# A change to a kernel

A Trainium2 kernel in raw Bass. Each change is traced through the code before it is run; then its result is given, and at the end why.

## The inputs

From the reference program:

~~~python
kernel_name = 'mk_vit_tower_d4_tok_img1024_r4_58a3f1'
~~~

The reference program's inputs, by name, type and shape:

~~~text
x: float32 [16, 3, 96, 96]
L0_tok_W: float32 [256, 768]
L0_tok_b: float32 [256]
L0_attn_A: float32 [256, 256]
L0_attn_B: float32 [256, 256]
L0_attn_C: float32 [256, 256]
L0_attn_gamma: float32 [256]
L0_attn_beta: float32 [256]
L0_ffn_rms_w: float32 [256]
L0_ffn_gate_w: float32 [8, 256]
L0_ffn_W1: float32 [8, 256, 1024]
L0_ffn_b1: float32 [8, 1024]
L0_ffn_W2: float32 [8, 1024, 256]
L0_ffn_b2: float32 [8, 256]
L1_attn_W_in: float32 [256, 512]
L1_attn_W_x: float32 [256, 288]
L1_attn_W_dt: float32 [256, 256]
L1_attn_b_dt: float32 [256]
L1_attn_A_log: float32 [256, 16]
L1_attn_D_param: float32 [256]
L1_attn_W_out: float32 [256, 256]
L1_attn_ln_g: float32 [256]
L1_attn_ln_b: float32 [256]
L1_ffn_gate_W: float32 [256, 4]
L1_ffn_gate_b: float32 [4]
L1_ffn_W1: float32 [4, 256, 256]
L1_ffn_b1: float32 [4, 256]
L1_ffn_g1: float32 [4, 256]
L1_ffn_be1: float32 [4, 256]
L1_ffn_W2: float32 [4, 256, 256]
L1_ffn_b2: float32 [4, 256]
L1_ffn_g2: float32 [4, 256]
L1_ffn_be2: float32 [4, 256]
L2_attn_w_up: float32 [1024, 256]
L2_attn_b_up: float32 [1024]
L2_attn_conv_w: float32 [512, 1, 4]
L2_attn_conv_b: float32 [512]
L2_attn_skip: float32 [512]
L2_attn_w_f: float32 [128, 4, 4]
L2_attn_w_i: float32 [128, 4, 4]
L2_attn_w_h: float32 [128, 4, 4]
L2_attn_w_down: float32 [256, 512]
L2_attn_b_down: float32 [256]
L2_ffn_gate_w: float32 [8, 256]
L2_ffn_w1: float32 [8, 256, 704]
L2_ffn_w2: float32 [8, 704, 256]
L2_ffn_w3: float32 [8, 256, 704]
L2_ffn_sw1: float32 [256, 384]
L2_ffn_sw2: float32 [384, 256]
L2_ffn_sw3: float32 [256, 384]
L3_attn_nu_log: float32 [128]
L3_attn_theta_log: float32 [128]
L3_attn_gamma_log: float32 [128]
L3_attn_B_re: float32 [128, 256]
L3_attn_B_im: float32 [128, 256]
L3_attn_C_re: float32 [256, 128]
L3_attn_C_im: float32 [256, 128]
L3_attn_D: float32 [256, 256]
L3_ffn_sg: float32 [704, 256]
L3_ffn_su: float32 [704, 256]
L3_ffn_sd: float32 [256, 704]
L3_ffn_rg: float32 [7, 704, 256]
L3_ffn_ru: float32 [7, 704, 256]
L3_ffn_rd: float32 [7, 256, 704]
L3_ffn_wr: float32 [7, 256]
L3_ffn_rb: float32 [7]
~~~

## The kernel

This version passes the check below. Parts that the changes do not touch are left out, as marked.

~~~python
from contextlib import ExitStack
import numpy as np
import concourse.bass as bass
from concourse import mybir
F32 = mybir.dt.float32
BF16 = mybir.dt.bfloat16
I32 = mybir.dt.int32
U32 = mybir.dt.uint32
ALU = mybir.AluOpType
ACT = mybir.ActivationFunctionType
AX = mybir.AxisListType
NB, L = 16, 36
T = NB * L
D = 256
KD = D // 128
TT = 96
NT = T // TT
TH = T // 2
# ... lines 19 to 22 left out
NS = 16
# ... lines 24 to 47 left out
for _name, _w in [("rms_w", KD), ("b_dt", KD), ("D_param", KD), ("A_log", KD * NS), ("g1", E1 * KD),
# ... lines 49 to 63 left out
def tower(nc, patches, w_tok, w_rnn, w_moe0, b2_moe0, w_in, w_x, w_dt, w_out, w_l1, be2_l1, w_up, w_gates, w_down,
# ... lines 65 to 67 left out
    with ctx:
# ... lines 69 to 71 left out
        def sem(name):
            if name not in sems:
                sems[name] = ctx.enter_context(nc.semaphore(name))
            return sems[name]
        PS = ctx.enter_context(nc.psum_tensor("PS", [128, 8, 512], F32))
        def CM(d, h):
            return PS[:, 2 * h + d, 0:TH]
# ... lines 79 to 85 left out
        ident = sb("ident", [128, 128])
# ... lines 87 to 98 left out
        wx_s = sb("wx_s", [128, KD, D + 2 * NS])
# ... lines 100 to 120 left out
        def take(*shape):
            nonlocal o
            o += int(np.prod(shape))
            return part(o - int(np.prod(shape)), *shape)
        def part(at, *shape):
            n = int(np.prod(shape))
            assert at + n <= ARENA, (at + n, ARENA)
            names = "abc"[:len(shape)]
            if len(shape) == 1:
                return arena[:, at:at + n]
            return arena[:, at:at + n].rearrange(f"p ({' '.join(names)}) -> p {' '.join(names)}",
                                                 **dict(zip(names, shape)))
# ... lines 133 to 137 left out
        y_s = [take(D) for _ in range(2)]
        sact = take(2, TH)
        shid = take(2, TH)
        Yg = take(2, NT * D)
        assert o <= ARENA, o
        wsh = sb("wsh", [128, sum(HLEN["ffn2"])])
        msk = sb("msk", [TT, 2, E, NT])
        mks = sb("mks", [TT, E, NT])
        cnt = sb("cnt", [TT, E, NT])
        pre = sb("pre", [TT, E, NT])
        posf = sb("posf", [TT, 2, E, NT])
        pos = sb("pos", [TT, 2, NT])
        posu = sb("posu", [TT, 2, NT], U32)
        nblk = sb("nblk", [TT, 3, E])
        wgt = sb("wgt", [TT, 2, NT])
        eid_f = sb("eid_f", [1, MAXB, E])
        eid_s = sb("eid_s", [1, MAXB])
        eid = sb("eid", [1, MAXB], I32)
        iob = sb("iob", [1, MAXB], I32)
        iobf = sb("iobf", [1, MAXB])
        zrow = sb("zrow", [128, D])
        patch_s = part(0, PATCH_K, T)
        wtok_s = part(PATCH_K * T, PATCH_K, D)
        HN = part(PATCH_K * (T + D), KD, T)
        o_ = PATCH_K * (T + D) + KD * T
        A_p = part(o_, 3 * KD * D // 2).bitcast(BF16).rearrange("p (i k d) -> p i k d", i=3, k=KD)
        A_rest = part(o_ + 3 * KD * D // 2, KD, D)
        h_p = part(o_ + 5 * KD * D // 2, 3 * KD * NB // 2).bitcast(BF16).rearrange("p (i k b l) -> p i k b l", i=3, k=KD, l=1)
        h_rest = part(o_ + 5 * KD * D // 2 + 3 * KD * NB // 2, KD, NB)
# ... lines 167 to 173 stand in the diff
        bcB = part(14 * U1, 4, T)
        bcC = part(16 * U1, 4, T)
        bc_s = part(18 * U1, T)
        A_s = part(18 * U1 + T, KD, NS)
        diagD = part(18 * U1 + T + KD * NS, KD, 128)
        n1 = part(0, NT, D)
        n1T = part(NT * D, KD, T)
        eu = part(NT * D + KD * T, 2, NT, D)
        r1, nmr1, r2, nmr2 = (sb(n, [TT, NT]) for n in ("r1", "nmr1", "r2", "nmr2"))
        U2 = KI * T
        wup_s = part(0, KD, 2 * INNER)
        wg_s = part(2 * 2 * INNER, 3, KI, 128)
        wdn_s = part(2 * 2 * INNER + 3 * KI * 128, KI, D)
        o2 = 2 * 2 * INNER + 3 * KI * 128 + KI * D
        xm = part(o2, KI, T)
        zz = part(o2 + U2, KI, T)
        ac = part(o2 + 2 * U2, KI, T)
        df = part(o2 + 3 * U2, KI, T)
        hsig = part(o2 + 4 * U2, KI, T)
        fi = part(o2 + 5 * U2, KI, 2, T)
        cosT, sinT, ncosg, cosg, sing = (sb(n, [128, L]) for n in ("cosT", "sinT", "nsinT", "cosg", "sing"))
        nsinT = ncosg
        lam = sb("lam", [128, T])
        lru_c = sb("lru_c", [128, 12])
        lt = [part(i * T, T) for i in range(10)]
        block = ctx.enter_context(nc.Block())
        STAGE = {"ffn0": 0, "ffn2": 1, "ffn3": 2}
        BLK0, USE0 = {}, {}
        n_, u_ = 0, [0, 0]
# ... lines 203 to 209 left out
        def over_blocks(eng, nb, emit):
            emit(0, 0, 0)
            with eng.Fori(0, (nb - 1) // 2) as i:
# ... lines 213 to 218 left out
        def inner(x):
            return x.rearrange("p (b l) -> p b l", l=L)[:, :, 1:L]
# ... lines 221 to 223 left out
        def _(sp):
# ... lines 225 to 229 left out
            load(ident[:, :], ident_in, "const")
# ... lines 231 to 249 left out
            def expert_blocks(name, w):
                s = STAGE[name]
                nb, at = NBLK[name], BLK0[name]
                def expert_of(b):
                    return sp.value_load(eid[0:1, bass.ds(b, 1)], min_val=0, max_val=NEXP[name] - 1)
                def half(e, p, x):
                    o_ = sum(HLEN[name][:x])
                    n_ = HLEN[name][x]
                    src = w[bass.ds(e, 1), :, o_:o_ + n_].rearrange("e p n -> (e p) n")
                    sp.dma_start(wbuf[p][:, o_:o_ + n_], src).then_inc(sem(f"w{p}{x}"), 16)
                def rows_in(b, p):
                    sp.dma_start(xslot[p], x_slots[bass.ds(SB * b, SB), :]).then_inc(sem(f"x{p}"), 16)
                def rows_out(b, p):
                    sp.wait_ge(sem("y_sb"), b + (at + 1 + 2))
                    sp.dma_start(y_slots[bass.ds(SB * b, SB), :], y_s[p]).then_inc(sem(f"y{p}"), 16)
# ... lines 265 to 287 left out
            sp.dma_start(bc_scratch, bc_s[0:2 * NS, :]).then_inc(sem("bc_stored"), 16)
            sp.wait_ge(sem("bc_stored"), 16)
            for n in range(4):
                sp.dma_start(bcB[:, n], bc_scratch[n:n + 1, :].to_broadcast([128, T])).then_inc(sem(f"B{n}"), 16)
                sp.dma_start(bcC[:, n], bc_scratch[NS + n:NS + n + 1, :].to_broadcast([128, T]))\
                    .then_inc(sem(f"C{n}"), 16)
            with sp.Fori(1, NS // 4) as i:
                for n in range(4):
                    sp.wait_ge(sem("dbx_done"), 4 * i + (n - 3))
                    sp.dma_start(bcB[:, n], bc_scratch[bass.ds(4 * i + n, 1), :].to_broadcast([128, T]))\
                        .then_inc(sem(f"B{n}"), 16)
                    sp.wait_ge(sem("hc_done"), 4 * i + (n - 1))
                    sp.dma_start(bcC[:, n], bc_scratch[bass.ds(4 * i + (NS + n), 1), :].to_broadcast([128, T]))\
# ... lines 301 to 314 left out
        def _(pe):
            def mm(out_, l, r, start=True, stop=True):
                return nc.tensor.matmul(out_, l, r, start=start, stop=stop, skip_group_check=True)
            def transpose_x(name):
                s = SUB[name]
                for j in range(NT):
                    pe.wait_ge(sem("xh_ready"), NT * s + j + 1)
                    for d in range(KD):
                        o_ = PS[:, 2 * (j // 3) + d, TT * (j % 3):TT * (j % 3 + 1)]
                        last = nc.tensor.transpose(o_, XH[:, j, 128 * d:128 * (d + 1)], ident[0:TT, 0:TT])
                    if j % 3 == 2:
                        last.then_inc(sem("xt_psum"), 1)
            def gate_logits(name):
                s = SUB[name]
                pe.wait_ge(sem("xt_ready"), 2 * s + 2)
                for j in range(NT):
                    for k in range(KD):
                        last = mm(PS[0:TT, 3, E * j:E * (j + 1)], XT[:, k, TT * j:TT * (j + 1)],
                                  gatew[:, GATES[name], k, :], k == 0, k == KD - 1)
                last.then_inc(sem("logits"), 1)
            def ranks(name):
                pe.wait_ge(sem("masks"), STAGE[name] + 1)
                mv_ = mks[:, :, :].rearrange("p e j -> p (e j)")
                mm(PS[0:TT, 3, 64:64 + E * NT], tri[:, 0, :], mv_)
                mm(PS[0:TT, 3, 128:128 + E * NT], tri[:, 1, :], mv_).then_inc(sem("ranks"), 1)
            def routed(name):
# ... lines 341 to 343 left out
                def x_transposes(b, hb, p):
                    pe.wait_ge(sem(f"x{p}"), 16 * hb + 16 * (USE0[name][p] + 1))
                    for d in range(KD):
                        last = nc.tensor.transpose(PS[:, 6 + p, SB * d:SB * (d + 1)], xslot[p][:, 128 * d:128 * (d + 1)],
                                                   ident[:, :])
                    last.then_inc(sem("xt_t"), 1)
                def up(b, hb, p, x):
# ... lines 351 to 360 left out
                    for v_, at_, f in parts_:
                        for k in range(KD):
                            o_ = k * nv * hu + f
                            last = mm(PS[:, 2 * x + v_, at_:at_ + SB], w_[:, o_:o_ + 128], xbT[p][:, k, :],
                                      k == 0, k == KD - 1)
                    last.then_inc(sem("upd"), 1)
                def down(b, p, x):
# ... lines 368 to 372 left out
                    for c in range(n_c):
                        rows_ = min(128, HU[name][x] - 128 * c)
                        last = mm(PS[:, 4 + p, 0:D], hid_b[x][0:rows_, SB * c:SB * (c + 1)],
# ... lines 376 to 387 left out
                with pe.Fori(0, (nb - 2) // 2) as i:
# ... lines 389 to 394 left out
            def residual_tiles(n_acc, halves):
                for j in range(3 * halves[0], 3 * halves[-1] + 3):
                    if j % 3 == 0:
                        pe.wait_ge(sem("yt_ready"), 2 * (n_acc - 1) + 1 + j // 3)
                    for d in range(KD):
                        last = nc.tensor.transpose(PS[0:TT, 4 + j // 2, (j % 2) * D + 128 * d:(j % 2) * D + 128 * (d + 1)],
                                                   YT[:, d, tsl(j)], ident[:, :])
                    last.then_inc(sem("tm_ready"), 1)
            def shared(name, widths, halves=(0, 1)):
# ... lines 404 to 406 left out
                def up(h, c):
# ... lines 408 to 410 left out
                    for v_ in range(2):
                        for k in range(KD):
                            o_ = (v_ * KD + k) * f + 128 * c
                            last = mm(PS[:, 4 + 2 * (i % 2) + v_, 0:TH], wsh[:, o_:o_ + 128], XT[:, k, hsl(h)],
                                      k == 0, k == KD - 1)
                    last.then_inc(sem("sup"), 1)
                def down(h, c):
# ... lines 418 to 421 left out
                    for d in range(KD):
                        o_ = 2 * KD * f + D * c + 128 * d
                        last = mm(PS[:, d, 0:TH], wsh[0:widths[c], o_:o_ + 128], shid[0:widths[c], i % 2, :],
# ... lines 425 to 433 left out
            def token_products(name, tiles_of, n_k, rhs, pre=None):
                s = SUB[name]
                for j in range(NT):
                    for k in range(n_k):
                        last = mm(TM(j), tiles_of(k, j), rhs(k), k == 0, k == n_k - 1)
                    last.then_inc(sem("tm_ready"), 1)
            def products_by_block(n_k, wait_for, tiles_of, rhs):
                for k in range(n_k):
                    wait_for(k)
                    for j in range(NT):
                        last = mm(TM(j), tiles_of(k, j), rhs(k), k == 0 and j % 2 == 0, k == n_k - 1)
                        if k == n_k - 1:
                            last.then_inc(sem("tm_ready"), 1)
            def tsl(j):
                return slice(TT * j, TT * (j + 1))
            def hsl(h):
                return slice(TH * h, TH * (h + 1))
# ... lines 451 to 456 left out
            for m in range(KD):
                for lh in range(2):
                    for k in range(KD):
                        xv = XT[:, k, :].rearrange("p (b l) -> p l b", l=L)[:, 18 * lh:18 * (lh + 1), :]
                        last = mm(PS[:, 4 + 2 * lh + m, 0:TH], wrnn_s[:, 1, k, 128 * m:128 * (m + 1)], xv, k == 0, False)
            last.then_inc(sem("rnn_x"), 1)
            HNv = HN[:, :, :].rearrange("p k (b l) -> p k b l", l=L)
            def rnn_step(lh, at, t):
                for i, (what, parts_of_a) in enumerate((("rnn_h", 3), ("rnn_h2", 2), ("rnn_h3", 1))):
                    pe.wait_ge(sem(what), t)
                    for a_ in range(parts_of_a):
                        for m in range(KD):
                            for k in range(KD):
                                last = mm(PS[:, 4 + 2 * lh + m, bass.ds(at, NB)], A_p[:, a_, k, 128 * m:128 * (m + 1)],
# ... lines 471 to 473 left out
            with pe.Fori(1, 18) as t:
                rnn_step(0, t * NB, t).then_inc(sem("rnn_z"), 1)
            with pe.Fori(18, 36) as t:
                rnn_step(1, t * NB - 18 * NB, t).then_inc(sem("rnn_z"), 1)
            pe.wait_ge(sem("rnn_h"), L)
# ... lines 479 to 483 left out
            for j in range(NT):
                last = nc.tensor.transpose(PS[0:E, j // 3, TT * (j % 3):TT * (j % 3 + 1)], comb[:, j, :],
                                           ident[0:TT, 0:TT])
            last.then_inc(sem("combT_psum"), 1)
            pe.wait_ge(sem("combT_ready"), 1)
            for j in range(NT):
                mm(TM(j), combT[:, tsl(j)], b20_s[:, :]).then_inc(sem("tm_ready"), 1)
            pe.wait_ge(sem("side_added"), 1)
            routed("ffn0")
            transpose_x("attn1")
            pe.wait_ge(sem("ld_l1a"), 64)
            pe.wait_ge(sem("xt_ready"), 2 * SUB["attn1"] + 2)
            for m in range(2 * KD):
                for h in range(2):
                    for k in range(KD):
                        last = mm(PS[:, 4 + 2 * (m % 2) + h, 0:TH], win_s[:, k, 128 * m:128 * (m + 1)], XT[:, k, hsl(h)],
                                  k == 0, k == KD - 1)
                last.then_inc(sem("xz_psum"), 1)
                if m == 1:
                    pe.wait_ge(sem("xz_read"), 2)
            for h in range(2):
                for k in range(KD):
                    last = mm(PS[0:2 * NS, h, 0:TH], wx_s[:, k, D:D + 2 * NS], xs[:, k, hsl(h)], k == 0, k == KD - 1)
            last.then_inc(sem("bc_psum"), 1)
            pe.wait_ge(sem("xz_read"), 4)
            for m in range(KD):
                for h in range(2):
                    for k in range(KD):
                        last = mm(PS[:, 4 + 2 * h + m, 0:TH], wx_s[:, k, 128 * m:128 * (m + 1)], xs[:, k, hsl(h)],
                                  k == 0, k == KD - 1)
            last.then_inc(sem("dr_psum"), 1)
            pe.wait_ge(sem("dr_ready"), 2)
            for m in range(KD):
                for h in range(2):
                    for k in range(KD):
                        last = mm(PS[:, 4 + 2 * h + m, 0:TH], wdt_s[:, k, 128 * m:128 * (m + 1)], dr[:, k, hsl(h)],
                                  k == 0, k == KD - 1)
# ... lines 521 to 536 stand in the diff
            transpose_x("ffn1")
            gate_logits("ffn1")
            def first_products(e):
                for q in range(NT // 2):
                    if e:
                        pe.wait_ge(sem("e1_n1"), 3 * (e - 1) + q + 1)
                    for j in (2 * q, 2 * q + 1):
                        z = PS[0:TT, q, (j % 2) * D:(j % 2 + 1) * D]
                        mm(z, ones3[:, :], bias_p[:, e * D:(e + 1) * D], True, False)
                        for k in range(KD):
                            last = mm(z, XT[:, k, tsl(j)], wl1_s[:, 0, e, k, :], False, k == KD - 1)
                    last.then_inc(sem("e1_z1"), 1)
            def n1_transposes(e):
                for q in range(NT // 2):
                    i = 3 * e + q
                    pe.wait_ge(sem("e1_n1"), i + 1)
                    if i >= 2:
                        pe.wait_ge(sem("e1_h"), i - 1)
                    for d in range(KD):
                        for j in (2 * q, 2 * q + 1):
                            last = nc.tensor.transpose(PS[:, 3 + 4 * (i % 2), (2 * d + j % 2) * TT:(2 * d + j % 2 + 1) * TT],
                                                       n1[0:TT, j, 128 * d:128 * (d + 1)], ident[0:TT, 0:TT])
                    last.then_inc(sem("e1_t"), 1)
            def second_products(e):
                for q in range(NT // 2):
                    pe.wait_ge(sem("e1_h"), 3 * e + q + 1)
                    if e:
                        pe.wait_ge(sem("e1_u"), 3 * (e - 1) + q + 1)
                    for j in (2 * q, 2 * q + 1):
                        z = PS[0:TT, 4 + q, (j % 2) * D:(j % 2 + 1) * D]
                        mm(z, ones3[:, :], bias_p[:, (E1 + e) * D:(E1 + e + 1) * D], True, False)
                        for k in range(KD):
                            last = mm(z, n1T[:, k, tsl(j)], wl1_s[:, 1, e, k, :], False, k == KD - 1)
                    last.then_inc(sem("e1_z2"), 1)
            def second_shifts():
                pe.wait_ge(sem("comb_ready"), GATES["ffn1"] + 1)
                for j in range(NT):
                    last = nc.tensor.transpose(PS[0:E, 3 + 4 * (j // 3), TT * (j % 3):TT * (j % 3 + 1)], comb[:, j, :],
                                               ident[0:TT, 0:TT])
                last.then_inc(sem("combT_psum"), 1)
                pe.wait_ge(sem("combT_ready"), GATES["ffn1"] + 1)
                for j in range(NT):
                    mm(TM(j), combT[:, tsl(j)], be2_s[:, :]).then_inc(sem("tm_ready"), 1)
# ... lines 580 to 595 left out
            for m in range(2 * KI):
                if m >= 4:
                    pe.wait_ge(sem("up_read"), m - 3)
                for h in range(2):
                    for k in range(KD):
                        last = mm(PS[:, 2 * (m % 4) + h, 0:TH], wup_s[:, k, 128 * m:128 * (m + 1)], XT[:, k, hsl(h)],
# ... lines 602 to 604 left out
            for m in range(KI):
                pe.wait_ge(sem("ac_ready"), m + 1)
                for g in (2, 0, 1):
                    if m >= 1:
                        pe.wait_ge(sem("hidden_read" if g == 2 else "gates_read"), m)
                    for h in range(2):
                        last = mm(PS[:, 2 * g + h, 0:TH], wg_s[:, g, m, :], ac[:, m, hsl(h)])
# ... lines 612 to 624 left out
            for v in range(2):
                for h in range(2):
                    for k in range(KD):
                        last = mm(PS[:, 4 + 2 * v + h, 0:TH], wlru_s[:, v, 128 * k:128 * (k + 1)], XT[:, k, hsl(h)],
# ... lines 629 to 631 left out
            for j in range(NT):
                mm(TM(j), lt[8][:, tsl(j)], wlru_s[:, 2, :], True, False)
                mm(TM(j), lt[9][:, tsl(j)], wlru_s[:, 3, :], False, False)
                for k in range(KD):
                    last = mm(TM(j), XT[:, k, tsl(j)], wlruD_s[:, k, :], False, k == KD - 1)
# ... lines 637 to 647 left out
        def _(act):
# ... lines 649 to 654 left out
            def xt_copy(name, scale=None, norms=1):
                square_root(norms)
                s = SUB[name]
                for h in range(2):
                    act.wait_ge(sem("xt_psum"), 2 * s + h + 1)
                    if scale is None:
                        nc.scalar.activation(XT[:, :, TH * h:TH * (h + 1)], PS[:, 2 * h:2 * h + 2, 0:TH], ACT.Copy)\
                            .then_inc(sem("xt_ready"), 1)
                    else:
                        for d in range(KD):
                            last = nc.scalar.activation(XT[:, d, TH * h:TH * (h + 1)], CM(d, h), ACT.Copy,
                                                        scale=col(scale, d))
                        last.then_inc(sem("xt_ready"), 1)
            def gate_exp(name, with_comb):
                g = GATES[name]
                act.wait_ge(sem("gate_shifted"), g + 1)
                nc.scalar.activation(ge[:, :, :], gl[:, :, :], ACT.Exp).then_inc(sem("gate_exp"), 1)
                if with_comb:
                    act.wait_ge(sem("combT_psum"), g + 1)
                    nc.scalar.activation(combT[:, :].rearrange("p (h t) -> p h t", h=2), PS[0:E, 0:2, 0:TH], ACT.Copy)\
                        .then_inc(sem("combT_ready"), 1)
            def routed(name):
                at, nb = BLK0[name], NBLK[name]
                two_in = name != "ffn0"
                def x_copy(b, p):
# ... lines 680 to 683 left out
                    else:
                        for d in range(KD):
                            last = nc.scalar.activation(xbT[p][:, d, :], PS[:, 6 + p, SB * d:SB * (d + 1)], ACT.Copy,
                                                        scale=col("rms_w", d))
# ... lines 688 to 712 left out
                with act.Fori(0, (nb - 2) // 2) as i:
# ... lines 714 to 719 left out
            def shared(name, steps, halves=(0, 1)):
                for i in range(SHN[name] + steps * halves[0], SHN[name] + steps * (halves[-1] + 1)):
# ... lines 722 to 724 left out
                    nc.scalar.activation(sact[:, i % 2, :], PS[:, 4 + 2 * (i % 2), 0:TH], ACT.Silu).then_inc(sem("ssilu"), 1)
                    if (i - SHN[name]) % steps == steps - 1:
                        h = (i - SHN[name]) // steps
                        act.wait_ge(sem("sdown"), i + 1)
                        nc.scalar.activation(YT[:, :, TH * h:TH * (h + 1)], PS[:, 0:2, 0:TH], ACT.Copy)\
                            .then_inc(sem("yt_ready"), 1)
            act.wait_ge(sem("ld_const"), 16 * 6)
            nc.scalar.activation(lru_c[:, 0:1], col("nu"), ACT.Exp).then_inc(sem("lru_a"), 1)
            nc.scalar.activation(lru_c[:, 2:3], col("theta"), ACT.Exp).then_inc(sem("lru_a"), 1)
            nc.scalar.activation(lru_c[:, 3:4], col("gamma"), ACT.Exp).then_inc(sem("lru_a"), 1)
            act.wait_ge(sem("lru_a"), 3)
            nc.scalar.activation(lru_c[:, 1:2], lru_c[:, 0:1], ACT.Exp, scale=-1.0).then_inc(sem("lru_b"), 1)
            xt_copy("attn0")
            HNv = HN[:, :, :].rearrange("p k (b l) -> p k b l", l=L)
# ... lines 739 to 741 left out
            with act.Fori(1, 18) as t:
                act.wait_ge(sem("rnn_z"), t)
                act.wait_ge(sem("rnn_x"), 1)
                nc.scalar.activation(h_p[:, 0], PS[:, 4:6, bass.ds(t * NB, NB)], ACT.Tanh).then_inc(sem("rnn_h1"), 1)
                nc.scalar.activation(HNv[:, :, :, bass.ds(t, 1)], PS[:, 4:6, bass.ds(t * NB, NB)], ACT.Tanh)\
                    .then_inc(sem("rnn_h"), 1)
            with act.Fori(18, 36) as t:
                act.wait_ge(sem("rnn_z"), t)
                act.wait_ge(sem("rnn_x"), 1)
                nc.scalar.activation(h_p[:, 0], PS[:, 6:8, bass.ds(t * NB - 18 * NB, NB)], ACT.Tanh).then_inc(sem("rnn_h1"), 1)
                nc.scalar.activation(HNv[:, :, :, bass.ds(t, 1)], PS[:, 6:8, bass.ds(t * NB - 18 * NB, NB)], ACT.Tanh)\
# ... lines 753 to 757 left out
            gate_exp("ffn0", True)
            act.sem_inc(sem("y_sb"), 2)
            act.sem_inc(sem("y0"), 16)
            act.sem_inc(sem("y1"), 16)
            routed("ffn0")
            xt_copy("attn1")
            for m in range(4):
                act.wait_ge(sem("xz_psum"), m + 1)
                b = 4 + 2 * (m % 2)
                dst = xs[:, m, :] if m < 2 else zs[:, m - 2, :]
                nc.scalar.activation(dst.rearrange("p (h t) -> p h t", h=2), PS[:, b:b + 2, 0:TH],
                                     ACT.Copy if m < 2 else ACT.Silu).then_inc(sem("xz_read"), 1)
            act.wait_ge(sem("bc_psum"), 1)
            for h in range(2):
                nc.scalar.activation(bc_s[0:2 * NS, TH * h:TH * (h + 1)], PS[0:2 * NS, h, 0:TH], ACT.Copy)\
                    .then_inc(sem("bc_rows"), 1)
            act.wait_ge(sem("dr_psum"), 1)
            for h in range(2):
                nc.scalar.activation(dr[:, :, TH * h:TH * (h + 1)], PS[:, 4 + 2 * h:6 + 2 * h, 0:TH], ACT.Copy)\
                    .then_inc(sem("dr_ready"), 1)
            act.wait_ge(sem("dt_psum"), 1)
            for m in range(KD):
                nc.scalar.activation(hs_[:, 1, m].rearrange("p (h t) -> p h t", h=2), PS[:, 4 + m:8:2, 0:TH], ACT.Abs,
                                     bias=col("b_dt", m)).then_inc(sem("dt_abs"), 1)
            act.wait_ge(sem("dt_abs"), KD)
            nc.scalar.activation(hs_[:, 0], hs_[:, 1], ACT.Exp, scale=-1.0).then_inc(sem("dt_e"), 1)
            act.wait_ge(sem("dt_u"), 1)
            nc.scalar.activation(dBx[:, 1], dBx[:, 0], ACT.Ln).then_inc(sem("dt_ln"), 1)
            nc.scalar.activation(A_s[:, :, :], colv[:, COL["A_log"]:COL["A_log"] + KD * NS]
                                 .rearrange("p (k n) -> p k n", k=KD), ACT.Exp).then_inc(sem("A_exp"), 1)
            act.wait_ge(sem("A_ready"), 1)
            act.wait_ge(sem("delta_ready"), 1)
            with act.Fori(0, NS // 2) as i:
                for n in range(2):
                    act.wait_ge(sem("scan_done"), 2 * i + (n + 1))
                    for d in range(KD):
                        act.wait_ge(sem("delta_ready"), 1)
                        last = nc.scalar.activation(inner(dA[:, n, d, :]), inner(dl[:, d, :]), ACT.Exp,
                                                    scale=A_s[:, d, bass.ds(2 * i + n, 1)])
                    last.then_inc(sem("dA_ready"), 1)
            xt_copy("ffn1", norms=2)
            gate_exp("ffn1", False)
            act.wait_ge(sem("combT_psum"), GATES["ffn1"] + 1)
            nc.scalar.activation(combT[:, :].rearrange("p (h t) -> p h t", h=2), PS[0:E, 3:8:4, 0:TH], ACT.Copy)\
                .then_inc(sem("combT_ready"), 1)
            for e in range(E1 + 1):
                if e < E1:
                    square_root()
                    act.wait_ge(sem("e1_r1"), e + 1)
                    for j in range(NT):
                        if e:
                            act.wait_ge(sem("e1_t"), 3 * e)
                        ins = nc.scalar.activation(n1[0:TT, j, :], PS[0:TT, j // 2, (j % 2) * D:(j % 2 + 1) * D],
                                                   ACT.Identity, bias=nmr1[:, j:j + 1], scale=r1[:, j:j + 1])
                        if j % 2:
                            ins.then_inc(sem("e1_n1"), 1)
                    for q in range(NT // 2):
                        i = 3 * e + q
                        act.wait_ge(sem("e1_t"), i + 1)
                        if e:
                            act.wait_ge(sem("e1_z2"), 3 * e)
                        for d in range(KD):
                            last = nc.scalar.activation(n1T[:, d, 2 * TT * q:2 * TT * (q + 1)],
                                                        PS[:, 3 + 4 * (i % 2), 2 * TT * d:2 * TT * (d + 1)], ACT.Relu,
                                                        bias=col("be1", e * KD + d), scale=col("g1", e * KD + d))
                        last.then_inc(sem("e1_h"), 1)
                if e:
                    f = e - 1
                    square_root()
                    act.wait_ge(sem("e1_r2"), f + 1)
                    for j in range(NT):
                        if f >= 2:
                            act.wait_ge(sem("e1_add"), 3 * (f - 2) + j // 2 + 1)
                        ins = nc.scalar.activation(eu[0:TT, f % 2, j, :], PS[0:TT, 4 + j // 2, (j % 2) * D:(j % 2 + 1) * D],
                                                   ACT.Identity, bias=nmr2[:, j:j + 1], scale=r2[:, j:j + 1])
# ... lines 833 to 835 left out
            for m in range(2 * KI):
# ... lines 837 to 839 left out
                nc.scalar.activation(dst.rearrange("p (h t) -> p h t", h=2), PS[:, b:b + 2, 0:TH],
# ... lines 841 to 846 left out
            for m in range(KI):
                act.wait_ge(sem("gates_psum"), m + 1)
                nc.scalar.activation(two(df[:, m, :]), PS[:, 4:6, 0:TH], ACT.Copy).then_inc(sem("hidden_read"), 1)
                for g in range(2):
                    nc.scalar.activation(two(fi[:, m, g]), PS[:, 2 * g:2 * g + 2, 0:TH], ACT.Abs)\
                        .then_inc(sem("g_abs"), 1)
                act.wait_ge(sem("g_abs"), 2 * m + 2)
                nc.scalar.activation(fi[:, m], fi[:, m], ACT.Exp, scale=-1.0).then_inc(sem("g_exp"), 1)
# ... lines 855 to 857 left out
            for m in range(KI):
# ... lines 859 to 861 left out
                for g, sign in ((0, 1.0), (1, -1.0)):
                    nc.scalar.activation(fi[:, m, g], xm[:, m, :], ACT.Sigmoid, scale=sign).then_inc(sem("sig"), 1)
# ... lines 864 to 874 left out
        def _(pool):
# ... lines 876 to 886 left out
            step(g.tensor_tensor(rest, bf, hi, ALU.subtract), 2)
            step(g.tensor_copy(mid, rest), 3)
            step(g.tensor_tensor(rest, rest, mid, ALU.subtract), 4)
            for i, src in enumerate((hi, mid, rest)):
                step(g.tensor_scalar(src, src, ident[0:3, i:i + 1], None, ALU.mult), 5 + i)
            step(g.tensor_tensor(rest, rest, mid, ALU.add), 8)
            g.tensor_tensor(bias_p[:, :], rest, hi, ALU.add).then_inc(sem("bias_ready"), 1)
            pool.wait_ge(sem("bias_ready"), 1)
            def dispatch(name, choices):
                s = STAGE[name]
                pool.wait_ge(sem("pos_ready"), s + 1)
                if s == 0:
                    pool.wait_ge(sem("slots_zero"), 16 * MAXB)
                for k in range(choices):
                    for j in range(NT):
                        pool.indirect_dma_start(x_slots, bass.IndirectOffsetOnAxis(ap=posu[:, k, j:j + 1], axis=0),
                                                XH[:, j, :], None).then_inc(sem("scattered"), 16)
            def collect(name, choices):
                s = STAGE[name]
                for p in range(2):
                    last = USE0[name][p] + (NBLK[name] + 1 - p) // 2
                    pool.wait_ge(sem(f"y{p}"), 16 * (last + 1))
                for j in range(NT):
                    for k in range(choices):
                        pool.indirect_dma_start(Yg[0:TT, k, j * D:(j + 1) * D], None, y_slots[0:SB * NBLK[name], :],
                                                bass.IndirectOffsetOnAxis(ap=posu[:, k, j:j + 1], axis=0))\
                            .then_inc(sem(f"row{k}{j}"), 16)
            dispatch("ffn0", 1)
            collect("ffn0", 1)
            pool.sem_inc(sem("hc_done"), 2)
            with pool.Fori(0, NS // 4) as i:
                for n in range(4):
                    pool.wait_ge(sem("scan_done"), 4 * i + (n + 3))
                    pool.wait_ge(sem("hc_read"), 4 * i + (n + 1))
                    pool.wait_ge(sem(f"C{n}"), 16 * i + 16)
                    nc.gpsimd.tensor_tensor(hC[:, n % 2, :, :], hs_[:, n % 2, :, :],
                                            bcC[:, n:n + 1, :].to_broadcast([128, KD, T]), ALU.mult)\
                        .then_inc(sem("hc_done"), 1)
            for e in range(E1):
                for q in range(NT // 2):
                    pool.wait_ge(sem("e1_u"), 3 * e + q + 1)
                    u = eu[0:TT, e % 2, 2 * q:2 * q + 2, :]
                    nc.gpsimd.tensor_tensor(u, u, row("g2", D, e)[:, None, :].to_broadcast([TT, 2, D]), ALU.mult)\
                        .then_inc(sem("e1_ug"), 1)
            for m in range(KI):
                pool.wait_ge(sem("g_ln"), m + 1)
                nc.gpsimd.tensor_tensor(fi[:, m, 0], fi[:, m, 0], fi[:, m, 1], ALU.subtract).then_inc(sem("ln_diff"), 1)
            for m in range(KI):
                pool.wait_ge(sem("h2_gate"), m + 1)
                nc.gpsimd.tensor_tensor(xm[:, m, :], df[:, m, :], zz[:, m, :], ALU.mult).then_inc(sem("h2_ready"), 1)
            dispatch("ffn2", 2)
            collect("ffn2", 2)
            dispatch("ffn3", 2)
            collect("ffn3", 2)
        @block.vector
        def _(dve):
            v = nc.vector
            chain = [0]
            def link(ins):
                chain[0] += 1
                ins.then_inc(sem("dve_step"), 1)
                dve.wait_ge(sem("dve_step"), chain[0])
            def mark(ins):
                chain[0] += 1
                ins.then_inc(sem("dve_step"), 1)
            def join():
                dve.wait_ge(sem("dve_step"), chain[0])
# ... lines 954 to 969 left out
            def all_stats(x):
                join()
                for j in range(NT):
                    mark(v.bn_stats(stats[:, j, :], x[:, j, :]))
                join()
# ... lines 975 to 981 left out
            def layer_norm_h():
                join()
                rsqrt(RSTD, mv[:, :, 1], LN_EPS)
                norm_to_xh()
            def gates(name, second, over_chosen, bias=None):
# ... lines 987 to 997 left out
                join()
                for j in range(NT):
                    mark(v.max(gm[:, j, :], gl[:, j, :]))
                join()
                for j in range(NT):
                    mark(v.max_index(gi[:, j, :], gm[:, j, :], gl[:, j, :]))
                join()
# ... lines 1005 to 1010 left out
                join()
# ... lines 1012 to 1037 left out
            def places(name, second):
# ... lines 1039 to 1055 left out
                join()
                mark(v.tensor_reduce(eid_s[:, :], eid_f[:, :, :], AX.X, ALU.add))
                mark(v.tensor_tensor(pre[:, :, :], pre[:, :, :], ej(PS[0:TT, 3, 64:64 + E * NT]), ALU.add))
                join()
# ... lines 1060 to 1064 left out
                join()
                for k in range(nk):
                    mark(v.tensor_reduce(pos[:, k, :], posf[:, k].rearrange("p e j -> p j e"), AX.X, ALU.add))
                join()
                v.tensor_copy(posu[:, 0:nk, :], pos[:, 0:nk, :]).then_inc(sem("pos_ready"), 1)
            def side_tiles(tm0, n, tiles=range(NT)):
# ... lines 1071 to 1080 left out
                join()
                dve.wait_ge(sem("side_added"), n)
            def shared(name, steps, halves=(0, 1)):
                for i in range(SHN[name] + steps * halves[0], SHN[name] + steps * (halves[-1] + 1)):
# ... lines 1085 to 1090 left out
                    v.tensor_tensor(shid[:, i % 2, :], sact[:, i % 2, :], PS[:, 5 + 2 * (i % 2), 0:TH], ALU.mult)\
# ... lines 1092 to 1119 left out
            def normed_residual(tm0, scale_row, shift_row):
# ... lines 1121 to 1127 left out
                join()
# ... lines 1129 to 1132 left out
                join()
# ... lines 1134 to 1141 left out
            HNv = HN[:, :, :].rearrange("p k (b l) -> p k b l", l=L)
            with dve.Fori(0, L - 1) as t:
                dve.wait_ge(sem("rnn_h"), t + 1)
                v.tensor_tensor(h_p[:, 1], HNv[:, :, :, bass.ds(t, 1)], h_p[:, 0], ALU.subtract).then_inc(sem("rnn_h2"), 1)
                v.tensor_tensor(h_rest[:, :, :, None], HNv[:, :, :, bass.ds(t, 1)], h_p[:, 0], ALU.subtract)\
# ... lines 1147 to 1161 left out
            join()
# ... lines 1163 to 1174 left out
            join()
            dve.wait_ge(sem("lru_sc"), 2)
            n = 1
            while n < L - 1:
                w = min(n, L - 1 - n)
                cr, si = cosT[:, n:n + 1], sinT[:, n:n + 1]
                C1, S1 = cosT[:, 1:1 + w], sinT[:, 1:1 + w]
                C2, S2 = cosT[:, n + 1:n + 1 + w], sinT[:, n + 1:n + 1 + w]
                mark(v.tensor_scalar(cosg[:, 0:w], S1, si, None, ALU.mult))
                mark(v.tensor_scalar(sing[:, 0:w], S1, cr, None, ALU.mult))
                join()
                mark(v.scalar_tensor_tensor(C2, C1, cr, cosg[:, 0:w], ALU.mult, ALU.subtract))
                mark(v.scalar_tensor_tensor(S2, C1, si, sing[:, 0:w], ALU.mult, ALU.add))
                join()
                n += w
            mark(v.tensor_scalar(cosg[:, :], cosT[:, :], c_(3), None, ALU.mult))
            mark(v.tensor_scalar(sing[:, :], sinT[:, :], c_(3), None, ALU.mult))
            mark(v.tensor_scalar(nsinT[:, :], sinT[:, :], -1.0, None, ALU.mult))
            link(v.memset(lam[:, :], 1.0))
            link(v.memset(lam[:, :].rearrange("p (b l) -> p b l", l=L)[:, :, 0:1], 0.0))
            link(v.tensor_scalar(lam[:, :], lam[:, :], c_(1), None, ALU.mult))
            collect("ffn0", 1, (1, 0))
            def residual(tm0):
                for q in range(NT // 2):
                    dve.wait_ge(sem("tm_ready"), tm0 + 2 * q + 2)
                    hp = H[:, 2 * q:2 * q + 2, :]
                    mark(v.tensor_tensor(hp, hp, TM(2 * q, 2).rearrange("p (j d) -> p j d", d=D), ALU.add))
                all_stats(H)
            layer_norm_h()
            for d in range(KD):
                last = v.tensor_scalar(diagD[:, d, :], ident[:, :], col("D_param", d), None, ALU.mult)
# ... lines 1206 to 1216 stand in the diff
            dve.wait_ge(sem("dt_u"), 1)
            link(v.scalar_tensor_tensor(ee, u, 1.0, ee, ALU.subtract, ALU.subtract))
            link(v.scalar_tensor_tensor(dl[:, :, :], dr[:, :, :], 0.0, ee, ALU.max, ALU.subtract))
            dve.wait_ge(sem("dt_ln"), 1)
            link(v.scalar_tensor_tensor(ln_u, u, 1.0, ln_u, ALU.is_gt, ALU.mult))
            v.tensor_tensor(dl[:, :, :], dl[:, :, :], ln_u, ALU.add).then_inc(sem("delta_ready"), 1)
            dve.wait_ge(sem("A_exp"), 1)
            v.tensor_scalar(A_s[:, :, :], A_s[:, :, :], -1.0, None, ALU.mult).then_inc(sem("A_ready"), 1)
            dve.wait_ge(sem("delta_ready"), 1)
            link(v.tensor_tensor(dx[:, :, :], dl[:, :, :], xs[:, :, :], ALU.mult))
            dve.sem_inc(sem("scan_done"), 2)
            def input_of(i, n):
                dve.wait_ge(sem(f"B{n}"), 16 * i + 16)
                dve.wait_ge(sem("scan_done"), 4 * i + (n + 1))
                v.tensor_tensor(dBx[:, n % 2, :, :], dx[:, :, :], bcB[:, n:n + 1, :].to_broadcast([128, KD, T]), ALU.mult)\
                    .then_inc(sem("dbx_done"), 1)
            def scan(i, n):
                dve.wait_ge(sem("dA_ready"), 4 * i + (n + 1))
                dve.wait_ge(sem("dbx_done"), 4 * i + (n + 1))
                dve.wait_ge(sem("hc_done"), 4 * i + (n + 1))
                v.tensor_tensor_scan(hs_[:, n % 2].rearrange("p k t -> p (k t)"),
# ... lines 1238 to 1243 stand in the diff
                    input_of(i + (n + 1) // 4, (n + 1) % 4)
                    scan(i, n)
            for n in range(4):
                if n < 3:
# ... lines 1248 to 1255 stand in the diff
            def add_pairs(e, stats_too=False):
                for q in range(NT // 2):
                    dve.wait_ge(sem("e1_ug"), 3 * e + q + 1)
                    dve.wait_ge(sem("e1_add"), 3 * (e - 1) + q + 1) if e else None
                    hp = H[:, 2 * q:2 * q + 2, :]
                    v.tensor_tensor(hp, hp, eu[0:TT, e % 2, 2 * q:2 * q + 2, :], ALU.add).then_inc(sem("e1_add"), 1)
                    if stats_too:
                        dve.wait_ge(sem("e1_add"), 3 * e + q + 1)
                        for j in (2 * q, 2 * q + 1):
                            tile_stats(H[:, j, :], j)
            def product_norm(ready, e, bank, scale, shift, done, weight=None):
                for j in range(NT):
                    dve.wait_ge(sem(ready), 3 * e + j // 2 + 1)
                    mark(v.bn_stats(stats[:, j, :], PS[0:TT, bank + j // 2, (j % 2) * D:(j % 2 + 1) * D]))
                join()
                for j in range(NT):
                    mark(v.bn_aggr(mv[:, j, :], stats[:, j, :]))
                join()
                rsqrt(scale[:, :], mv[:, :, 1], LN_EPS)
                if weight is not None:
                    link(v.tensor_tensor(scale[:, :], scale[:, :], weight, ALU.mult))
                v.scalar_tensor_tensor(shift[:, :], mv[:, :, 0], -1.0, scale[:, :], ALU.mult, ALU.mult)\
                    .then_inc(sem(done), 1)
                dve.wait_ge(sem(done), e + 1)
            weights("ffn1", True, True, True)
            for e in range(E1 + 1):
                if e < E1:
                    product_norm("e1_z1", e, 0, r1, nmr1, "e1_r1")
                if e == 0:
# ... lines 1285 to 1287 left out
                    join()
# ... lines 1289 to 1299 left out
            dve.sem_inc(sem("ffn1_out"), 1)
# ... lines 1301 to 1303 left out
            for m in range(KI):
                dve.wait_ge(sem("up_read"), m + 1)
                link(v.tensor_scalar(df[:, m, :], xm[:, m, :], col("conv_w", 4 * m + 3), col("conv_b", m), ALU.mult, ALU.add))
                for back in range(1, 4):
                    xv = xm[:, m, :].rearrange("p (b l) -> p b l", l=L)[:, :, 0:L - back]
                    dv = df[:, m, :].rearrange("p (b l) -> p b l", l=L)[:, :, back:L]
# ... lines 1310 to 1316 left out
            for m in range(KI):
                dve.wait_ge(sem("g_abs"), 2 * m + 2)
                link(v.tensor_scalar(two(xm[:, m, :]), PS[:, 2:4, 0:TH], 0.0, None, ALU.min))
                v.scalar_tensor_tensor(two(xm[:, m, :]), PS[:, 0:2, 0:TH], 0.0, two(xm[:, m, :]), ALU.min,
# ... lines 1321 to 1325 left out
            for m in range(KI):
# ... lines 1327 to 1330 left out
                mark(v.memset(fi[:, m, 0].rearrange("p (b l) -> p b l", l=L)[:, :, 0:1], 0.0))
                join()
                link(v.tensor_tensor_scan(xm[:, m, :], fi[:, m, 0], df[:, m, :], 0.0, ALU.mult, ALU.add))
                xv = xm[:, m, :].rearrange("p (b l) -> p b l", l=L)
                v.scalar_tensor_tensor(df[:, m, :].rearrange("p (b l) -> p b l", l=L),
                                            ac[:, m, :].rearrange("p (b l) -> p b l", l=L), col("skip", m),
                                            xv[:, :, L - 1:L].to_broadcast([128, NB, L]), ALU.mult, ALU.add)\
                    .then_inc(sem("h2_gate"), 1)
            residual(5 * NT)
            join()
# ... lines 1341 to 1350 left out
            ur = PS[:, 4:6, 0:TH].rearrange("p h (b l) -> p h b l", l=L)
            ui = PS[:, 6:8, 0:TH].rearrange("p h (b l) -> p h b l", l=L)
            def tab(t):
                return t[:, None, None, :].to_broadcast([128, 2, NB // 2, L])
            def tab3(t):
                return t[:, None, :].to_broadcast([128, NB, L])
            def hb(x):
                return x.rearrange("p (h b l) -> p h b l", h=2, l=L)
            def bl(x):
                return x.rearrange("p (b l) -> p b l", l=L)
# ... lines 1361 to 1364 left out
            join()
            mark(v.tensor_tensor(lt[4], lt[0], lt[1], ALU.add))
            mark(v.tensor_tensor(lt[5], lt[2], lt[3], ALU.subtract))
            join()
            mark(v.tensor_tensor_scan(lt[6], lam[:, :], lt[4], 0.0, ALU.mult, ALU.add))
            mark(v.tensor_tensor_scan(lt[7], lam[:, :], lt[5], 0.0, ALU.mult, ALU.add))
            join()
# ... lines 1372 to 1375 left out
            join()
# ... lines 1377 to 1389 left out
            dve.sem_inc(sem("out_tile"), 3)
# ... lines 1391 to 1393 left out
def kernel(**inputs):
# ... lines 1395 to 1437 left out
    for n, name in enumerate(("w_f", "w_i", "w_h")):
# ... lines 1439 to 1453 left out
    al = x["L1_attn_A_log"].reshape(KD, 128, NS).transpose(1, 0, 2).reshape(128, KD * NS)
# ... lines 1455 to 1472 left out
    out = nc.dram_tensor("out", (NB, L, D), F32, kind="ExternalOutput").ap()
    bc_scratch = nc.dram_tensor("bc_scratch", (2 * NS, T), F32, kind="Internal").ap()
# ... lines 1475 to 1479 left out
~~~

## The check

Each version is built for the chip and then run in the instruction-level simulator with its race detector on. The run must end, and the outputs must be finite and agree with the reference within bounds. A version can fail by a data race, a semaphore race, a deadlock, NaN or inf, wrong values, a read of memory that it has not written, or a refusal by the build. The simulator fills memory that was never written with NaN and refuses most reads of bytes that still belong to an earlier tile. The race detector takes semaphore waits and drains, with what follows from them, as order. Queue order serves between TensorE's matmuls and transposes, except in the row-tile case below; on another engine it does not order a compute instruction's write after an earlier compute instruction's read, whatever the distance. It also counts as data races, when nothing orders them, two engines on one PSUM bank and 32-partition quadrant, reads included; two matmuls from different row tiles of one tiling mode into one bank and quadrant; and two Pool instructions in which different Q7 cores both read or both write the same 16 partitions, the cores being counted from each operand's start partition. A wait on an engine's compute instruction covers its earlier compute instructions. Most reads of SBUF or PSUM bytes last written under another tensor's name are refused, padding included.

## Change 1, to the kernel above

~~~diff
--- before.py
+++ after.py
@@ -167,7 +167,10 @@
         bias_f = [part(PATCH_K * (T + D) + (KD + 4 + 4 * i) * T, NROW - NROW_BC)[0:3] for i in range(4)]
         U1 = KD * T
         xs, zs, dr, dl, dx, ys = (part(i * U1, KD, T) for i in range(6))
-        dA = part(6 * U1, 2, KD, T)
+        dA = PS[:, 3:8, :].rearrange("p b c -> p (b c)")[:, 0:2 * U1].rearrange("p (n k t) -> p n k t", n=2, k=KD)
+        Y_CUT = 512
+        Y_PARTS = [(0, slice(0, Y_CUT), PS[:, 0, 0:Y_CUT]), (1, slice(0, Y_CUT), PS[:, 1, 0:Y_CUT]),
+                   (0, slice(Y_CUT, T), PS[:, 2, 0:T - Y_CUT]), (1, slice(Y_CUT, T), PS[:, 2, T - Y_CUT:2 * (T - Y_CUT)])]
         dBx = part(8 * U1, 2, KD, T)
         hs_ = part(10 * U1, 2, KD, T)
         hC = part(12 * U1, 2, KD, T)
@@ -521,16 +524,14 @@
             last.then_inc(sem("dt_psum"), 1)
             pe.wait_ge(sem("bc_rows"), 2)
             pe.wait_ge(sem("diag_ready"), 1)
-            for h in range(2):
-                for d in range(KD):
-                    mm(CM(d, h), diagD[:, d, :], xs[:, d, hsl(h)], True, False)
+            for i, (d, ts, acc) in enumerate(Y_PARTS):
+                mm(acc, diagD[:, d, :], xs[:, d, ts], i < 3, False)
             pe.sem_inc(sem("hc_read"), 2)
             with pe.Fori(0, NS // 2) as i:
                 for n in range(2):
                     pe.wait_ge(sem("hc_done"), 2 * i + (n + 3))
-                    for h in range(2):
-                        for d in range(KD):
-                            last = mm(CM(d, h), ident[:, :], hC[:, n, d, hsl(h)], False, False)
+                    for d, ts, acc in Y_PARTS:
+                        last = mm(acc, ident[:, :], hC[:, n, d, ts], False, False)
                     last.then_inc(sem("hc_read"), 1)
             pe.wait_ge(sem("ys_ready"), 1)
             token_products("attn1", lambda k, j: ys[:, k, tsl(j)], KD, lambda k: wout_s[:, k, :])
@@ -1206,11 +1207,13 @@
                 mark(last)
             join()
             dve.sem_inc(sem("diag_ready"), 1)
-            mark(v.memset(dA[:, :, :, :].rearrange("p n k (b l) -> p (n k b) l", l=L)[:, :, 0:1], 0.0))
             dve.wait_ge(sem("dt_abs"), KD)
             for m in range(KD):
                 mark(v.tensor_scalar(dr[:, m, :].rearrange("p (h t) -> p h t", h=2), PS[:, 4 + m:8:2, 0:TH],
                                      col("b_dt", m), None, ALU.add))
+            join()
+            v.memset(dA[:, :, :, :].rearrange("p n k (b l) -> p (n k b) l", l=L)[:, :, 0:1], 0.0)\
+                .then_inc(sem("dA_zero"), 1)
             ee, u, ln_u = hs_[:, 0], dBx[:, 0], dBx[:, 1]
             dve.wait_ge(sem("dt_e"), 1)
             v.tensor_scalar(u, ee, 1.0, None, ALU.add).then_inc(sem("dt_u"), 1)
@@ -1238,6 +1241,7 @@
                                      dA[:, n % 2].rearrange("p k t -> p (k t)"),
                                      dBx[:, n % 2].rearrange("p k t -> p (k t)"), 0.0, ALU.mult, ALU.add)\
                     .then_inc(sem("scan_done"), 1)
+            dve.wait_ge(sem("dA_zero"), 1)
             input_of(0, 0)
             with dve.Fori(0, NS // 4 - 1) as i:
                 for n in range(4):
@@ -1248,8 +1252,9 @@
                     input_of(NS // 4 - 1, n + 1)
                 scan(NS // 4 - 1, n)
             dve.wait_ge(sem("hc_read"), NS + 2)
-            link(v.tensor_tensor(ys[:, :, 0:TH], PS[:, 0:2, 0:TH], zs[:, :, 0:TH], ALU.mult))
-            v.tensor_tensor(ys[:, :, TH:T], PS[:, 2:4, 0:TH], zs[:, :, TH:T], ALU.mult).then_inc(sem("ys_ready"), 1)
+            link(v.tensor_tensor(ys[:, :, 0:Y_CUT], PS[:, 0:2, 0:Y_CUT], zs[:, :, 0:Y_CUT], ALU.mult))
+            y_tail = PS[:, 2, 0:KD * (T - Y_CUT)].rearrange("p (k t) -> p k t", k=KD)
+            v.tensor_tensor(ys[:, :, Y_CUT:T], y_tail, zs[:, :, Y_CUT:T], ALU.mult).then_inc(sem("ys_ready"), 1)
             normed_residual(3 * NT, "ln_g", "ln_b")
             layer_norm_h()
             gates("ffn1", True, True, "gate_b1")
~~~

### Trace

1. The hunks, in order.
 - Hunk 1: `dA` leaves the SBUF arena (it was `part(6 * U1, ...)`) and becomes a view of `PS` banks 3 to 7. `Y_CUT = 512` and `Y_PARTS` define four accumulators in banks 0, 1 and 2.
 - Hunk 2: the TensorE diagonal products, with start flag `i < 3`, and the `hC` accumulation go to `Y_PARTS` instead of `CM(d, h)`.
 - Hunk 3: the VectorE memset of the `dA` zero columns moves after the `dr` reads of banks 4 to 7 and now increments the new semaphore `dA_zero`.
 - Hunk 4: `dve.wait_ge(sem("dA_zero"), 1)` is added before `input_of(0, 0)`.
 - Hunk 5: the `ys` products read banks 0 and 1 (512 columns each) and the tail in bank 2.

2. Geometry of `dA`. T = 576, KD = 2, U1 = 1152. Banks 3 to 7 hold 5 * 512 = 2560 fp32, and the view takes 2304. Element (n, k, t) sits at flat 1152n + 576k + t.
 - Bank 3 holds flat 0..511, bank 4 512..1023, bank 5 1024..1535, bank 6 1536..2047, and bank 7 from 2048.
 - `dA[0]` is flat 0..1151: banks 3, 4 and columns 0..127 of bank 5.
 - `dA[1]` is flat 1152..2303: columns 128..511 of bank 5, then bank 6, then columns 0..255 of bank 7.
 Bank 5 therefore holds parts of both buffers.

3. Accumulators. Parts 0 and 1 are full 512-column outputs in banks 0 and 1. Part 2 is bank 2 columns 0..63, part 3 is columns 64..127, so `T - Y_CUT` = 64. Each output stays in one bank. Does the false start flag on part 3 lose anything? Part 2 starts and clears the bits of bank 2 on all four quadrants, then sets only columns 0..63. Part 3 finds its bits clear and overwrites, which the Trainium skill gives as the sound idiom for two groups in a bank on disjoint columns. Later matmuls have start False and find set bits, so they add. The values are right.

4. Are banks 0 to 2 free when the diagonal products start? ScalarE reads banks 0 and 1 for `bc_s` and increments `bc_rows` twice; TensorE has `pe.wait_ge(sem("bc_rows"), 2)`. Bank 2 was last read by ScalarE in `xt_copy("attn1")`, and TensorE waited for `xt_ready` at `2 * SUB["attn1"] + 2` before the `win_s` products. Both uses are covered.

5. Does the moved memset meet another engine in banks 3 to 7? TensorE wrote banks 4 to 7 for the dt products. ScalarE read them with `ACT.Abs` and counts `dt_abs`; VectorE waits for `dt_abs` at KD, and ScalarE's own first pass waited for `dt_psum`. VectorE's reads are marked and followed by `join()`, which covers its write after its reads. Bank 3 was last read by `xt_copy("attn1")`, which precedes `dt_abs` on ScalarE. TensorE is at that time only in banks 0 to 2. No conflict arises here.

6. Memset against the first ScalarE exponential: `act.wait_ge(sem("delta_ready"), 1)` is met by a VectorE compute instruction issued after the memset, and a wait on an engine's compute instruction covers its earlier compute instructions. The zero columns (t a multiple of 36) and `inner` (the other 35 per group) together fill the whole of `dA`, so no unwritten byte is scanned. `dA_zero` is awaited before the scans, so VectorE's own read is ordered too.

7. Operand legality. ScalarE writes fp32 to PSUM, which is allowed. In `v.tensor_tensor_scan` the first input is in PSUM, while `dBx` and `hs_` stay in SBUF; that is at most one tensor input from PSUM. VectorE's `ys` products likewise have one PSUM input. GpSimd touches `hC`, `hs_` and `bcC`, all in SBUF. The flattened scan input is contiguous over 1152 fp32. Nothing is refused here.

8. Is the ScalarE write of one `dA` buffer ordered against the VectorE scan of the other? This mattered little in SBUF, where the buffers were disjoint. Now it concerns bank 5. The semaphore values for the first trip are:
 - `dve.sem_inc(sem("scan_done"), 2)` sets `scan_done` to 2 before any scan.
 - ScalarE i = 0, n = 0 waits for `scan_done` >= 1, writes `dA[0]`, and makes `dA_ready` 1.
 - ScalarE i = 0, n = 1 waits for `scan_done` >= 2, which the same initial increment satisfies, and writes `dA[1]` from flat 1153 up, in bank 5.
 - VectorE `scan(0, 0)` waits for `dA_ready` >= 1, `dbx_done` >= 1 and `hc_done` >= 1. `pool.sem_inc(sem("hc_done"), 2)` supplies the last. It then reads flat 0..1151, ending in bank 5 columns 0..127.
 Nothing in the scan's waits asks for `dA_ready` 2, and nothing in ScalarE's n = 1 wait asks for `scan_done` 3. The two run unordered in bank 5 on all 128 partitions.

9. Could another wait close it indirectly? ScalarE's remaining wait, `delta_ready` at 1, precedes both. `dbx_done` at 1 comes from VectorE's own `input_of(0, 0)`, which depends on the `B0` load, `scan_done` >= 1 and earlier VectorE work. The `B0` and `bc_stored` chain runs through ScalarE's `bc_rows`, earlier than the exponentials. None of these depends on ScalarE's second exponential. So no indirect edge exists.

10. A middle trip, i = 3: ScalarE n = 0 waits for `scan_done` >= 7, meaning five real scans (indices 0 to 4) are done. It writes index 6 into `dA[0]`, including k = 1 in bank 5. VectorE may be in scan index 5, which reads `dA[1]` from bank 5 column 128, since that scan needs only `dA_ready` >= 6. The last trip, i = 7, n = 1, waits for 16, meaning 14 scans; it writes index 15 while scan 14 reads `dA[0]`. The overlap recurs each step. The Trainium skill's PSUM page says that two engines on one bank and quadrant collide even at disjoint columns, and asks for guarding by bank and not by address.

11. The remaining places. TensorE accumulates in banks 0 to 2 during the scans, apart from `dA`. VectorE reads `ys` after `hc_read` reaches NS + 2 = 18, which covers the sixteen increments plus the two initial ones. The tail view orders k = 0 at columns 0..63 and k = 1 at 64..127, matching `Y_PARTS`. `token_products` start only after `ys_ready`, which follows all scans. The definition of `TM` is left out, but that wait comes after every `dA` use. There is no circular wait: `dA_zero` is raised by VectorE before its own wait.

12. Weighing. The arithmetic, flags and operand rules hold, and no deadlock appears. The one fault is that 1152 columns per buffer is not a whole number of 512-column banks, so bank 5 is shared between ScalarE's write of one `dA` half and VectorE's scan of the other, with the two-deep pipeline leaving them unordered from the first pair onward. The forecast is a data race reported as a PSUM bank conflict, ahead of any value comparison.

Verdict before the run: it fails with a data race (chance of passing: 4 in 100).

### Result

The version failed with a data race.

~~~text
PsumBankConflict: PSUM bank conflict (core 0): DVE READ(PS) and the earlier Activation WRITE(PS) both use PSUM bank 5, partitions 0-31, and nothing orders them: the earlier instruction is Activation instruction #241 and engine DVE is only synchronized with Activation instructions through #240.
Prior Instruction I-2686 : ACT Activation out=[dt.float32@PS_set+2689:[[4096, 128], [36, 16], [1, 35]]] in=[dt.float32@arena_set+3457:[[22500, 128], [36, 16], [1, 35]], 0, dt.float32@arena_set:R[Activation_tmp_2684][[22500, 128], [1, 1]], 0] func=ActivationFunctionType.Exp 
Current Instruction I-3895 : DVE TensorScalarPtr wait:S[hc_done]>=R[DVE_tmp_3890] out=[dt.float32@arena_set+11520:[[22500, 128], [1, 1152]]] in=[dt.float32@PS_set+1536:[[4096, 128], [1, 1152]], 0, dt.float32@arena_set+9216:[[22500, 128], [1, 1152]]] op0=AluOpType.mult reverse0=False op1=AluOpType.add reverse1=False apply_transpose=False is_tensor_scalar_addr=False is_scalar_tensor_tensor=True is_tensor_tensor_scan=True negate_second_output=False  update:S[scan_done]++1
~~~

## Trying a fix

Steps 8 to 10 found this fault: Activation #241, I-2686, writes `dA[1]` from PS column 2689 (1536 + 1153), while DVE I-3895 scans `dA[0]` from column 1536 over 1152 columns; both touch bank 5. Synchronization reached only #240, so each exponential pair needs the preceding scan in its wait.

~~~diff
--- before.py
+++ after.py
@@ -791,5 +791,5 @@
             with act.Fori(0, NS // 2) as i:
                 for n in range(2):
-                    act.wait_ge(sem("scan_done"), 2 * i + (n + 1))
+                    act.wait_ge(sem("scan_done"), 2 * i + (n + 2))
                     for d in range(KD):
                         act.wait_ge(sem("delta_ready"), 1)
~~~

With the initial count of 2, index k waits for scans 0 to k-1, while scan k already waits for `dA_ready` k+1; writes and scans alternate in bank 5. Index 0 needs 2, supplied at once, and the last needs 17, reached after fifteen scans, so no circle appears. Among the scans, `hc_done` needs only earlier ones. The cost is lost overlap between exponentials and scans. A fault hidden in the new accumulators or left-out lines is the remaining risk. Chance of passing: 88 in 100.

The patched version passed the check.

The run confirms that ordering the exponentials behind the preceding scan clears the conflict; the patched version was not run on a chip. The patch cures the fault with more order than needed: the n = 0, d = 0 exponential writes banks 3 and 4, while the preceding scan reads 5 to 7. It gives up all overlap between exponentials and scans, but keeps `dA` in PSUM. That half could be released earlier by its own wait.

## Why change 1 failed

The deciding rule is the PSUM page's, and the check applies it too: two engines need an order between their accesses to one bank and 32-partition quadrant, even at disjoint columns. In the passing kernel `dA = part(6 * U1, 2, KD, T)` kept the buffers in SBUF, where disjoint columns were enough.

A chip is exposed too: the page measured `PSUM_COLLISION` for a ScalarE write beside a VectorE read at disjoint columns. Whether these two overlap in time on a chip was not run.

The trace in hindsight. Step 8 decided it, and step 2 supplied the bank 5 split.

One sentence of step 11 is misworded: after `hc_read` reaches 18, VectorE reads the accumulators in banks 0 to 2 and writes `ys`; it does not read `ys`. Nothing in the verdict rests on it.

Step 9 leaves out `input_of(0, 1)`, which the printed loop calls before `scan(0, 0)` as `input_of(i + (n + 1) // 4, (n + 1) % 4)`; its `scan_done` wait for 2 is also met at the start, so the conclusion holds. The first result settles the doubt about an indirect edge. The patched version, which keeps `Y_PARTS`, supports the start flags of step 3 in the simulator.

To carry over. When a double buffer moves from SBUF to PSUM, compute each buffer's first and last bank; if two buffers share a bank and a 32-partition quadrant, every two accesses there by different engines must be ordered, reads included, although their columns are disjoint.
